# Metaformer layer: layer norm, gated circular convolution, projection, top-2 mixture of experts

A Trainium2 kernel in raw Bass, and a series of changes to it. Each change is traced through the code, then its result is given.

The kernel takes the images two at a time and works through each pair in blocks of `R = 4` rows. In the first phase the sync engine loads blocks into the four slots of `xin`, vector computes moments, gpsimd the reciprocal root, and scalar and vector normalise into the two slots of `xc`. Scalar then copies `xc` to the high f16 half of `XN`, while vector (`DVE_LO = 2` rows) and gpsimd (the rest) write the low half. After halo copies the tensor engine convolves each channel with `circ`, and a second blockwise phase projects, normalises again, routes and sums the experts. The engines run independently and are ordered against one another by semaphores, whose counts in the blockwise phases follow the block number n.

## The inputs

The reference program's inputs, by name, type and shape:

~~~text
x: float32 [4, 128, 128, 128]
L0_conv_A_kernel: float32 [128, 7, 7]
L0_conv_B_kernel: float32 [128, 7, 7]
L0_conv_gate_A_kernel: float32 [128, 7, 7]
L0_conv_gate_B_kernel: float32 [128, 7, 7]
L0_conv_W_out: float32 [128, 128]
L0_conv_b_out: float32 [128]
L0_ffn_router_w: float32 [128, 8]
L0_ffn_router_b: float32 [8]
L0_ffn_expert_w: float32 [8, 128, 128]
L0_ffn_expert_b: float32 [8, 128]
~~~

## The kernel

This version passes the check below. Parts that the changes do not touch are left out, as marked.

~~~python
import concourse.bass as bass
from concourse import mybir
from contextlib import ExitStack
def metaformer_layer(nc, x, A_kernel, B_kernel, gate_A_kernel, gate_B_kernel, W_out, b_out,
                     router_w, router_b, expert_w, expert_b, out):
    f32, f16, bf16 = mybir.dt.float32, mybir.dt.float16, mybir.dt.bfloat16
    i32, u32 = mybir.dt.int32, mybir.dt.uint32
    ALU = mybir.AluOpType
    ACT = mybir.ActivationFunctionType
    AX = mybir.AxisListType.X
    NB, H, W, C = x.shape
    E = router_w.shape[1]
    KS = A_kernel.shape[1]
    RAD = KS // 2
    STEPS = 8
    PAIR = 2
    PAIRS = NB // PAIR
    R = 4
    QI = H // R
    Q = PAIR * QI
    HP = H + 2 * RAD
    NT = 2 * KS * 2
    SPAN = 16
    DIAG = 2 * (SPAN - 1 + RAD) + 1
    MID = SPAN - 1 + RAD
    GRP = 2
    KSC = 256.0
    EPS_SCAN, EPS1, EPS2 = 1e-6, 1e-6, 1e-5
    F0 = 1.0 - 2.0 ** -STEPS
    CW = 2 * KS - 1
    CR = NB * CW
    HALF = E // 2
    LN_EXP_SET = 6
    DVE_LN = 1
    DVE_LO = 2
    def dve_rows(k):
        return R - 1 if k % 2 == 0 else R
# ... lines 38 to 40 left out
    with ctx:
        def sb(name, shape, dt):
            return ctx.enter_context(nc.sbuf_tensor(name, shape, dt))
        def pb(name, shape, dt):
            return ctx.enter_context(nc.psum_tensor(name, shape, dt))
        def sem(name):
            return ctx.enter_context(nc.semaphore(name))
        XN = sb("XN", [128, C, PAIR * HP, 2], f16)
        circ = sb("circ", [128, 2 * GRP, W, NT], f16)
        xin = sb("xin", [128, 4, R, C], f32)
        xc = sb("xc", [128, 2, R, C], f32)
        hT = sb("hT", [128, R, W], f32)
        x1 = xin
        xTh = sb("xTh", [128, 2, R, W], f16)
        xTl = sb("xTl", [128, 2, R, W], f16)
# ... lines 56 to 66 left out
        rwl = sb("rwl", [128, E], f16)
        ones3 = sb("ones3", [128, 128], bf16)
        brow = sb("brow", [128, C], bf16)
        bblk = sb("bblk", [96, R, C], f16)
        rb4 = sb("rb4", [128, R, E], f32)
        iota8 = sb("iota8", [128, R, E], f32)
        mhalf = sb("mhalf", [128, 16], f32)
        epst = sb("epst", [128, 2, R], f32)
        NSC = 5
        GB, BB, EW, RW, EB = range(NSC)
        pw2 = sb("pw2", [128, NSC], f32)
        inv = sb("inv", [128, NSC], f32)
        sc = sb("sc", [128, 12], f32)
        KAP, IKAP, NSG, SBV, ISE, SR, SEB, KWE = range(8)
        stats = sb("stats", [128, 2, R, 6], f32)
        mv = sb("mv", [128, 4, R, 2], f32)
        ve = sb("ve", [128, 2, R], f32)
        rstd = sb("rstd", [128, 2, R], f32)
        lg = sb("lg", [128, R, E], f32)
        mx = sb("mx", [128, R, 8], f32)
        mi = sb("mi", [128, R, 8], u32)
        oh1 = sb("oh1", [128, R, E], f32)
        oh2 = sb("oh2", [128, R, E], f32)
        gap = sb("gap", [128, R], f32)
        eg2 = sb("eg2", [128, R], f32)
        wden = sb("wden", [128, R], f32)
        w1 = sb("w1", [128, R], f32)
        w2 = sb("w2", [128, R], f32)
        wt1 = sb("wt1", [128, R, E], f32)
        wt2 = sb("wt2", [128, R, E], f32)
        wsel = sb("wsel", [128, 2, R, E], f32)
        nmr = sb("nmr", [128, 2, R], f32)
        wscl = sb("wscl", [128, R * E], f32)
        wcat = sb("wcat", [128, 3, R * E], f16)
        wTs = sb("wTs", [96, 128], f16)
        def ytmp(n):
            return ys[:, n * 512:(n + 1) * 512].rearrange("p (s n) -> p s n", s=2)
        t_eg, t_rs, t_v, t_relu, t_l, t_hp = [ytmp(n) for n in range(6)]
        xnf = XN[:, :, :, :].rearrange("p c r l -> p (c r l)").bitcast(f32)
        used = [0]
        def tmp(n):
            used[0] += n
            return xnf[:, used[0] - n:used[0]]
# ... lines 110 to 134 left out
        NCV = 3
# ... lines 136 to 138 left out
        PT = pb("PT", [128, R, W], f32)
        PX = pb("PX", [128, R, W], f32)
        PW = pb("PW", [128, R, C], f32)
        PM = pb("PM", [128, 512], f32)
        PY = [pb(f"PY{i}", [128, 512], f32) for i in range(4)]
        PR = PM[:, 0:R * E]
        PWT = PM[0:96, 256:256 + 64].bitcast(f16)
        tbl = nc.dram_tensor("circulant_table", [C, DIAG, NT], f16).ap()
        fixed = nc.dram_tensor("corner_rows", [CR, KS, C], f32).ap()
# ... lines 148 to 225 left out
        block = ctx.enter_context(nc.Block())
        def loop(eng, a, b, step, body, peel=False):
            if peel or b - a <= step:
                for k in range(min(step, b - a)):
                    body(a, k)
                a += step
            if a >= b:
                return
            assert (b - a) % step == 0
            with eng.Fori(0, (b - a) // step, 1) as turn:
                for k in range(step):
                    body(turn * step + a, k)
        def wait_pos(eng, s, value, at_least_one):
            if at_least_one:
                eng.wait_ge(s, value)
        NW_IN = 4 + 3 + 12 + 1 + 1
        PARTS = ((0, CW // 2, H - CW // 2), (CW // 2, CW - CW // 2, 0))
        @block.sync
        def _(sp):
# ... lines 245 to 248 left out
            sp.dma_start(w_raw, W_out).then_inc(weights_in, 16)
            sp.wait_ge(zeroed, 1)
            for part in range(3):
                for r in range(R):
                    at = (part * R + r) * E
                    sp.dma_start(eb_raw[at:at + E, r], expert_b).then_inc(weights_in, 16)
            sp.dma_start(brf[0:1, :], b_out.rearrange("(o c) -> o c", o=1)).then_inc(weights_in, 16)
            rb_src = bass.AP(tensor=router_b.tensor, offset=0, ap=[[0, 128], [0, R], [1, E]])
            sp.dma_start(rb4[:, :, :], rb_src).then_inc(weights_in, 16)
            for b in range(NB):
                for ph, nh, h0 in PARTS:
                    for pw, nw, w0 in PARTS:
                        at = b * CW + ph
                        sp.dma_start(cx[at:at + nh, pw:pw + nw],
                                     x[b, h0:h0 + nh, w0:w0 + nw, :]).then_inc(corner_in, 16)
            sp.wait_ge(setup_v, S_TABLE)
            sp.dma_start(tbl, table).then_inc(table_out, 16)
            sp.wait_ge(setup_v, S_B3)
            for k in range(3):
                sp.dma_start(brow[k:k + 1, :], b3[0:1, k]).then_inc(brow_in, 16)
            sp.wait_ge(setup_v, S_CFIX)
            sp.dma_start(fixed, cfix[0:CR]).then_inc(fixed_out, 16)
            sp.wait_ge(table_out, 16)
            sp.wait_ge(fixed_out, 16)
            sp.wait_ge(zeroed, 4)
            parts = [0]
            for pair in range(PAIRS):
                n0, m0 = pair * Q, pair * C
                def ln_load(q, k):
                    if not (pair == 0 and isinstance(q, int) and q + k < 4):
                        sp.wait_ge(ln_xa, q + (n0 + k - 3))
                        sp.wait_ge(ln_xc, q + (n0 + k - 3))
                    sp.dma_start(xin[:, k % 4], xt[:, bass.ds((q + (n0 + k)) * R, R), :])\
                      .then_inc(x_in[k % 4], 16)
                if pair:
                    sp.wait_ge(acc_ready, n0)
                loop(sp, 0, 4, 4, ln_load)
                loop(sp, 4, Q, 4, ln_load)
                def circ_load(c, k):
                    slot, g = GRP * k, GRP * k
                    if not (pair == 0 and isinstance(c, int)):
                        sp.wait_ge(conv_done, c + (m0 + g - GRP))
                    def band(p0, w0, w1, wrap=0):
                        v0, v1 = W - w1, W - w0
                        diag = v0 + p0 - (W - 1) + wrap
                        src = bass.AP(tensor=tbl.tensor, offset=(c + g) * (DIAG * NT) + (MID + diag) * NT,
                                      ap=[[NT, SPAN], [DIAG * NT, GRP], [1, (v1 - v0) * NT]])
                        dst = circ[p0:p0 + SPAN, slot:slot + GRP, v0:v1, :].rearrange("p c w n -> p c (w n)")
                        sp.dma_start(dst, src).then_inc(circ_in[k], 16)
                    for p0 in range(0, W, SPAN):
# ... lines 299 to 306 left out
                def x2_load(q, k, first, last):
                    n = q + (n0 + k)
                    slot = k % 4
                    dst = xin[:, slot]
                    src = xt[:, bass.ds(n * R, R), :]
                    if not (first or last):
                        sp.dma_start(dst, src).then_inc(x2_in[slot], 16)
# ... lines 314 to 319 left out
                    r0, r1, f0 = rows
                    sp.dma_start(xin[0:RAD + 1, slot, r0:r1],
                                 fixed[f0:f0 + r1 - r0, RAD:KS].rearrange("r w c -> w r c"))\
                      .then_inc(x2_part, 16)
                    parts[0] += 1
                    sp.wait_ge(x2_part, 16 * parts[0])
                    sp.dma_start(xin[W - RAD:W, slot, r0:r1],
                                 fixed[f0:f0 + r1 - r0, 0:RAD].rearrange("r w c -> w r c"))\
                      .then_inc(x2_in[slot], 16)
                def ahead(q, k, first=False, last=False):
                    sp.wait_ge(acc_ready, q + (n0 + k + 1))
                    x2_load(q, k + 4, first, last)
                def store(q, k):
                    n = q + (n0 + k)
                    sp.wait_ge(out_ready, n + 1)
                    sp.dma_start(ot[:, bass.ds(n * R, R), :], outs[:, k % 2]).then_inc(out_sent[k % 2], 16)
                def both(q, k):
                    ahead(q, k)
                    store(q, k)
                sp.wait_ge(ln_hi, n0 + Q)
                for q in range(4):
                    x2_load(0, q, q == 0, False)
                loop(sp, 0, QI - 8, 4, both)
                for q in range(QI - 8, QI):
                    ahead(0, q, q + 4 == QI, q + 4 == QI - 1)
                    store(0, q)
                loop(sp, QI, Q - 8, 4, both)
                for q in range(Q - 8, Q):
                    if q + 4 < Q:
                        ahead(0, q, False, q + 4 == Q - 1)
                    store(0, q)
            for k in range(2):
                sp.wait_ge(out_sent[k], 16 * PAIRS * Q // 2)
        @block.gpsimd
        def _(g):
            g.memset(eb_raw, 0.0).then_inc(zeroed, 1)
            g.memset(table, 0.0).then_inc(zeroed, 1)
            g.memset(brow[:, :], 0.0).then_inc(zeroed, 1)
            g.memset(ones3[:, :], 1.0)
            g.memset(onesf, 1.0)
            g.memset(mhalf[:, :], -0.5)
            g.memset(epst[:, 0], EPS1)
            g.memset(epst[:, 1], EPS2)
            for e in range(E):
                g.memset(iota8[:, :, e:e + 1], float(e))
            g.memset(w_abs, 0.0)
            g.memset(identf[:, :], 0.0)
            g.memset(mirror[:, :], 0.0)
            g.memset(ident[:, :], 0.0).then_inc(consts, 1)
            g.wait_ge(consts, 1)
            g.affine_select(out=mirror[:, :], in_=mirror[:, :], compare_op=ALU.not_equal, fill=1.0,
                            base=-127, pattern=[[1, 128]], channel_multiplier=1).then_inc(consts, 1)
            for m in (identf, ident):
                g.affine_select(out=m[:, :], in_=m[:, :], compare_op=ALU.not_equal, fill=1.0,
                                base=0, pattern=[[-1, 128]], channel_multiplier=1).then_inc(consts, 1)
            g.memset(circ[:, :, :, :], 0.0).then_inc(zeroed, 1)
            g.wait_ge(setup_v, S_CVE)
            g.tensor_tensor(crs[0:CR], cve[0:CR], mhalf[0:CR, 0:CW], ALU.pow).then_inc(setup_g, 1)
            for pair in range(PAIRS):
                n0, m0 = pair * Q, pair * C
                def ln_root(q, k):
                    n = q + (n0 + k)
                    g.wait_ge(ln_ve, n + 1)
                    wait_pos(g, ln_xa, n - 1, not (isinstance(q, int) and n < 2))
                    wait_pos(g, ln_xc, n - 1, not (isinstance(q, int) and n < 2))
                    g.tensor_tensor(rstd[:, k % 2], ve[:, k % 2], mhalf[:, 0:R], ALU.pow).then_inc(ln_rstd, 1)
                def ln_low(q, k):
                    n = q + (n0 + k)
                    g.wait_ge(ln_hi, n + 1)
                    at = (q + k) * R + ((q + k) // QI) * (2 * RAD) + RAD
                    view = XN[:, :, bass.ds(at + DVE_LO, R - DVE_LO), :]
                    g.tensor_tensor(view[:, :, :, 1], xc[:, k % 2, DVE_LO:R].rearrange("p r c -> p c r"),
                                    view[:, :, :, 0], ALU.subtract).then_inc(ln_lo, 1)
                def ln_both(q, k):
                    ln_root(q, k + 2)
                    ln_low(q, k)
                if pair:
                    g.wait_ge(xc2_ready, n0)
                ln_root(0, 0)
                ln_root(0, 1)
                loop(g, 0, Q - 4, 4, ln_both, pair == 0)
                for k in range(Q - 4, Q - 2):
                    ln_both(0, k)
                ln_low(0, Q - 2)
                ln_low(0, Q - 1)
                g.wait_ge(ln_lo, n0 + Q)
                g.wait_ge(ln_lod, n0 + Q)
                xi = XN[:, :, :, :].rearrange("p c (b r) l -> p c b (r l)", b=PAIR).bitcast(i32)
                for b in range(PAIR):
                    g.tensor_copy(xi[:, :, b, 0:RAD], xi[:, :, b, H:H + RAD]).then_inc(halo, 1)
                    g.tensor_copy(xi[:, :, b, H + RAD:HP], xi[:, :, b, RAD:2 * RAD]).then_inc(halo, 1)
                def h_low(c, k):
                    m = c + (m0 + k)
                    g.wait_ge(h_hi, m + 1)
                    view = XN[:, bass.ds(c + k, 1), :, :].rearrange("p o (b r) l -> p (o b) r l", b=PAIR)
                    g.tensor_tensor(view[:, :, RAD:RAD + H, 1],
                                    t_hp[:, k % 2].rearrange("p (b r) -> p b r", b=PAIR),
                                    view[:, :, RAD:RAD + H, 0], ALU.subtract).then_inc(h_lo, 1)
                loop(g, 0, C, 2, h_low)
                def root2(q, k):
                    n = q + (n0 + k)
                    g.wait_ge(ag2, n + 1)
                    g.tensor_tensor(ve[:, k % 2], mv[:, k % 2, :, 1], epst[:, 1], ALU.add)\
                     .then_inc(ve2, 1)
                    g.wait_ge(ve2, n + 1)
                    g.tensor_tensor(rstd[:, k % 2], ve[:, k % 2], mhalf[:, 0:R], ALU.pow).then_inc(rstd2, 1)
                def spread(q, k):
                    n = q + (n0 + k)
                    s = k % 2
                    g.wait_ge(w2_ready, n + 1)
                    g.tensor_tensor(wt1[:, :, :], oh1[:, :, :],
                                    w1[:, :].unsqueeze(2).broadcast_to([128, R, E]), ALU.mult).then_inc(wt_ready, 1)
                    g.tensor_tensor(wt2[:, :, :], oh2[:, :, :],
                                    w2[:, :].unsqueeze(2).broadcast_to([128, R, E]), ALU.mult).then_inc(wt_ready, 1)
                    g.wait_ge(wt_ready, 2 * n + 2)
                    wait_pos(g, acc_ready, n - 1, not (isinstance(q, int) and n < 2))
                    g.tensor_tensor(wsel[:, s], wt1[:, :, :], wt2[:, :, :], ALU.add).then_inc(w_ready, 1)
                def spread_low(q, k):
                    n = q + (n0 + k)
                    g.wait_ge(wh_ready, n + 1)
                    g.tensor_tensor(wcat[:, 1], wscl[:, :], wcat[:, 0], ALU.subtract).then_inc(wcat_ready, 1)
                def sum_row(q, k, r):
# ... lines 442 to 444 left out
                    if r >= dve_rows(k):
                        g.tensor_tensor(yr[:, 0:512], yr[:, 0:512], yr[:, 512:1024], ALU.add).then_inc(sum_8, 1)
                        count = n // 2 if isinstance(n, int) else (q + n0) // 2 + k // 2
                        g.wait_ge(sum_8, count + 1)
                    g.tensor_tensor(yr[:, 0:256], yr[:, 0:256], yr[:, 256:512], ALU.add).then_inc(sum_a, 1)
                    g.wait_ge(sum_a, n * R + r + 1)
                    wait_pos(g, out_ready, n, not (isinstance(q, int) and n < 1))
                    g.tensor_tensor(ysum[:, r], yr[:, 0:128], yr[:, 128:256], ALU.add).then_inc(sum_b, 1)
                def final(q, k):
                    n = q + (n0 + k)
                    g.wait_ge(sum_b, R * n + R)
                    g.wait_ge(acc_ready, n + 1)
                    g.tensor_tensor(outs[:, k % 2], acc[:, k % 2], ysum[:, :, :], ALU.add).then_inc(out_ready, 1)
                def step(t, k, a3, a2, a1, a0):
                    if a0:
# ... lines 460 to 472 left out
                for k in (-3, -2, -1):
                    step(0, k, True, k > -3, k > -2, False)
                loop(g, 0, Q - 4, 4, lambda t, k: step(t, k, True, True, True, True), pair == 0)
                for k in range(Q - 4, Q):
                    step(0, k, k + 3 < Q, k + 2 < Q, k + 1 < Q, True)
        @block.scalar
        def _(a):
# ... lines 480 to 482 left out
            def corner(src, dst, func, **kw):
                a.activation(dst, src, func, **kw).then_inc(setup_a, 1)
# ... lines 485 to 491 left out
            corner(flat[0], ctm[0], ACT.Exp, scale=-1.0)
            corner(flat[1], ctm[1], ACT.Exp, scale=-1.0)
            a.wait_ge(setup_v, S_CVAL)
            corner(ctm[2], ctm[4], ACT.Abs)
            corner(ctm[3], ctm[6], ACT.Exp)
            a.wait_ge(setup_a, A_ABS)
            corner(ctm[4], ctm[5], ACT.Exp, scale=-1.0)
            a.wait_ge(setup_a, A_EXPN)
            corner(ctm[5], ctm[7], ACT.Ln, bias=1.0)
            for pair in range(PAIRS):
                n0, m0 = pair * Q, pair * C
                def ln_high(q, k):
                    n = q + (n0 + k)
                    a.wait_ge(nmr_ready, n + 1)
                    wait_pos(a, ln_lo, n - 1, not (isinstance(q, int) and n < 2))
                    wait_pos(a, ln_lod, n - 1, not (isinstance(q, int) and n < 2))
                    for r in range(DVE_LN, R):
                        ins = a.activation(xc[:, k % 2, r], xin[:, k % 4, r], ACT.Identity,
                                           scale=rstd[:, k % 2, r:r + 1], bias=nmr[:, k % 2, r:r + 1])
                    ins.then_inc(ln_xa, 1)
                    a.wait_ge(ln_xc, n + 1)
                    a.wait_ge(ln_xa, n + 1)
                    at = (q + k) * R + ((q + k) // QI) * (2 * RAD) + RAD
                    a.activation(XN[:, :, bass.ds(at, R), 0], xc[:, k % 2].rearrange("p r c -> p c r"),
                                 ACT.Copy).then_inc(ln_hi, 1)
                loop(a, 0, Q, 4, ln_high, pair == 0)
                def gate(c, k):
                    m = c + (m0 + k)
                    a.wait_ge(conv_done, m + 1)
                    wait_pos(a, gate_rec, m - 1, not (isinstance(c, int) and m < 2))
                    a.activation(t_eg[:, k % 2], PY[k % 4][:, 0:256], ACT.Exp,
                                 scale=sc[:, NSG:NSG + 1]).then_inc(gate_exp, 1)
# ... lines 524 to 533 left out
                def conv_end(c, k):
                    gate(c, k + 1)
                    softplus_log(c, k)
                gate(0, 0)
                loop(a, 0, C - 4, 4, conv_end, pair == 0)
                for k in range(C - 4, C - 1):
                    conv_end(0, k)
                softplus_log(0, C - 1)
                def h_copy(q, k):
                    n = q + (n0 + k)
                    a.wait_ge(t1_done, n + 1)
                    wait_pos(a, wout_done, n, not (isinstance(q, int) and n < 1))
                    a.activation(hT[:, :, :], PT[:, :, :], ACT.Copy).then_inc(hT_ready, 1)
                def x_high(q, k):
                    n = q + (n0 + k)
                    a.wait_ge(t2_done, n + 1)
                    wait_pos(a, moe_done, (n - 1) * R, not (isinstance(q, int) and n < 2))
                    a.activation(xTh[:, k % 2], PX[:, :, :], ACT.Copy).then_inc(xTh_ready, 1)
                def w_copy(q, k):
                    n = q + (n0 + k)
                    a.wait_ge(wT_done, n + 1)
                    wait_pos(a, pb_done, n, not (isinstance(q, int) and n < 1))
                    a.activation(wTs[:, :], PWT, ACT.Copy).then_inc(wTs_ready, 1)
# ... lines 557 to 568 left out
                def normalise(q, k):
                    n = q + (n0 + k)
                    a.wait_ge(nmr2, n + 1)
                    wait_pos(a, t2_done, n - 1, not (isinstance(q, int) and n < 2))
                    for r in range(R):
                        ins = a.activation(xc[:, k % 2, r], x1[:, k % 4, r], ACT.Identity,
                                           scale=rstd[:, k % 2, r:r + 1], bias=nmr[:, k % 2, r:r + 1])
                    ins.then_inc(xc2_ready, 1)
                def w_parts(q, k):
                    n = q + (n0 + k)
                    a.wait_ge(w_ready, n + 1)
                    wait_pos(a, wT_done, n, not (isinstance(q, int) and n < 1))
                    a.activation(wscl[:, :], wsel[:, k % 2].rearrange("p r e -> p (r e)"), ACT.Copy,
                                 scale=sc[:, KWE:KWE + 1]).then_inc(wscl_ready, 1)
                    a.wait_ge(wscl_ready, n + 1)
                    a.activation(wcat[:, 0:3:2], wscl[:, :].unsqueeze(1).broadcast_to([128, 2, R * E]),
                                 ACT.Copy).then_inc(wh_ready, 1)
                def gap_exp(q, k):
                    n = q + (n0 + k)
                    a.wait_ge(gap_ready, n + 1)
                    a.activation(eg2[:, :], gap[:, :], ACT.Exp).then_inc(e_ready, 1)
# ... lines 590 to 608 left out
                for k in (-3, -2, -1):
                    step(0, k, True, k > -3, k > -2, False)
                loop(a, 0, Q - 4, 4, lambda t, k: step(t, k, True, True, True, True), pair == 0)
                for k in range(Q - 4, Q):
                    step(0, k, k + 3 < Q, k + 2 < Q, k + 1 < Q, True)
        @block.vector
        def _(v):
            done = [0]
            def setup(ins):
                done[0] += 1
                ins.then_inc(setup_v, 1)
                v.wait_ge(setup_v, done[0])
            def after(name):
                assert done[0] == SETUP[name], (name, done[0])
            v.wait_ge(weights_in, 16 * NW_IN)
            v.wait_ge(consts, 4)
            v.wait_ge(zeroed, 3)
            for col, src in ((GB, kraw[:, 0]), (BB, kraw[:, 1])):
                setup(v.tensor_reduce(w_abs[:, col:col + 1], src.rearrange("p i j -> p (i j)"), AX, ALU.max,
                                      apply_absolute_value=True))
            setup(v.tensor_reduce(w_abs[:, EW:EW + 1], we_raw.rearrange("p e c -> p (e c)"), AX, ALU.max,
                                  apply_absolute_value=True))
            setup(v.tensor_reduce(w_abs[:, RW:RW + 1], rw_raw, AX, ALU.max, apply_absolute_value=True))
            setup(v.tensor_reduce(w_abs[0:96, EB:EB + 1], eb_raw[0:96].rearrange("p r c -> p (r c)"), AX,
                                  ALU.max, apply_absolute_value=True))
            after("ABS")
            v.wait_ge(setup_p, P_ABST)
            setup(v.tensor_reduce(colmax[0:NSC], PM[0:NSC, 0:128], AX, ALU.max))
            setup(v.tensor_scalar(diag5[0:NSC], identf[0:NSC, 0:NSC], colmax[0:NSC, 0:1], None, ALU.mult))
            after("DIAG")
            v.wait_ge(setup_p, P_MAX)
            setup(v.tensor_scalar(pw2[:, :], PM[:, 128:128 + NSC], 2.0 ** -60, None, ALU.max))
            setup(v.tensor_scalar(pw2[:, :].bitcast(i32), pw2[:, :].bitcast(i32), 0x7F800000, None,
                                  ALU.bitwise_and))
            setup(v.reciprocal(inv[:, :], pw2[:, :]))
            def scale(dst, src, *ops):
                (o1, v1), (o2, v2) = ops if len(ops) == 2 else (ops[0], (None, None))
                if o2 is None:
                    setup(v.tensor_scalar(sc[:, dst:dst + 1], src, v1, None, o1))
                else:
                    setup(v.tensor_scalar(sc[:, dst:dst + 1], src, v1, v2, o1, o2))
            WS = 1.0 / KSC
# ... lines 651 to 702 left out
            L = CR - 2 * RAD
# ... lines 704 to 715 left out
            for k in range(2):
                setup(v.tensor_scalar(ctm[k], ctm[k], 1.0, None, ALU.add))
                setup(v.reciprocal(ctm[k], ctm[k]))
            setup(v.tensor_tensor(ctm[2], ccv[:, 2].rearrange("p w r -> p (w r)"), ctm[0], ALU.mult))
# ... lines 720 to 728 left out
            setup(v.scalar_tensor_tensor(out=ctm[0], in0=ctm[2], scalar=0.0, in1=ctm[7], op0=ALU.max,
                                         op1=ALU.add))
            setup(v.tensor_scalar(ctm[6], ctm[6], 1.0, None, ALU.add))
            setup(v.reciprocal(ctm[1], ctm[6]))
            setup(v.tensor_scalar(ctm[2], ctm[1], -1.0, 1.0, ALU.mult, ALU.add))
            power = ctm[1]
            free = [ctm[4], ctm[5]]
            terms = 1
            while terms < STEPS:
                setup(v.scalar_tensor_tensor(out=ctm[2], in0=power, scalar=1.0, in1=ctm[2], op0=ALU.add,
                                             op1=ALU.mult))
                terms *= 2
                if terms < STEPS:
                    nxt = free.pop(0)
                    setup(v.tensor_tensor(nxt, power, power, ALU.mult))
                    power = nxt
            setup(v.tensor_scalar(ctm[2], ctm[2], -F0, None, ALU.add))
            setup(v.scalar_tensor_tensor(out=ctm[3], in0=ctm[0], scalar=EPS_SCAN, in1=ctm[2], op0=ALU.add,
                                         op1=ALU.mult))
            after("CDELTA")
            v.wait_ge(setup_p, P_CW)
            for half, bank in ((0, PY[0]), (1, PY[1])):
                lo, hi = (0, 4) if half == 0 else (4, KS)
                setup(v.tensor_tensor(cfix[0:CR, lo:hi], cx[0:CR, RAD + lo:RAD + hi],
                                      bank[0:CR, 0:(hi - lo) * C].rearrange("p (w c) -> p w c", c=C), ALU.add))
            after("CFIX")
            for pair in range(PAIRS):
                n0, m0 = pair * Q, pair * C
                def ln_stat(q, k):
                    n = q + (n0 + k)
                    nd = n // 4 if isinstance(n, int) else (q + n0) // 4 + k // 4
                    v.wait_ge(x_in[k % 4], nd * 16 + 16)
                    for r in range(R):
                        ins = v.bn_stats(stats[:, k % 2, r], xin[:, k % 4, r])
                    ins.then_inc(ln_stats, 1)
                def ln_moments(q, k):
                    for r in range(R):
                        ins = v.bn_aggr(mv[:, k % 4, r], stats[:, k % 2, r])
                    ins.then_inc(ln_aggr, 1)
                def ln_eps(q, k):
                    n = q + (n0 + k)
                    v.wait_ge(ln_aggr, n + 1)
                    wait_pos(v, ln_rstd, n - 1, not (isinstance(q, int) and n < 2))
                    v.tensor_scalar(ve[:, k % 2], mv[:, k % 4, :, 1], EPS1, None, ALU.add).then_inc(ln_ve, 1)
                def ln_apply(q, k, ahead):
                    n = q + (n0 + k)
                    v.wait_ge(ln_rstd, n + 1)
                    wait_pos(v, ln_xa, n - 1, not (isinstance(q, int) and n < 2))
                    v.scalar_tensor_tensor(out=nmr[:, k % 2], in0=mv[:, k % 4, :, 0], scalar=-1.0,
                                           in1=rstd[:, k % 2], op0=ALU.mult, op1=ALU.mult)\
                     .then_inc(nmr_ready, 1)
                    wait_pos(v, ln_lo, n - 1, not (isinstance(q, int) and n < 2))
                    wait_pos(v, ln_lod, n - 1, not (isinstance(q, int) and n < 2))
                    if ahead:
                        v.wait_ge(ln_stats, q + (n0 + k + 3))
                    for r in range(DVE_LN):
                        ins = v.tensor_scalar(xc[:, k % 2, r], xin[:, k % 4, r], mv[:, k % 4, r, 0:1],
                                              rstd[:, k % 2, r:r + 1], ALU.subtract, ALU.mult)
                    ins.then_inc(ln_xc, 1)
                def ln_low(q, k):
                    n = q + (n0 + k)
                    v.wait_ge(ln_hi, n + 1)
                    at = (q + k) * R + ((q + k) // QI) * (2 * RAD) + RAD
                    view = XN[:, :, bass.ds(at, DVE_LO), :]
                    v.tensor_tensor(view[:, :, :, 1], xc[:, k % 2, 0:DVE_LO].rearrange("p r c -> p c r"),
                                    view[:, :, :, 0], ALU.subtract).then_inc(ln_lod, 1)
                def ln_step(q, k, ahead, behind):
                    if ahead:
                        ln_stat(q, k + 2)
                    ln_apply(q, k, ahead)
                    if ahead:
                        ln_moments(q, k + 2)
                    if behind:
                        ln_low(q, k - 1)
                    if ahead:
                        ln_eps(q, k + 2)
                if pair == 0:
                    v.wait_ge(fixed_out, 16)
                    v.wait_ge(brow_in, 48)
# ... lines 808 to 813 left out
                for k in range(4):
                    ln_step(0, k, True, k > 0)
                loop(v, 4, Q - 4, 4, lambda q, k: ln_step(q, k, True, True))
                for k in range(Q - 4, Q):
                    ln_step(0, k, k + 2 < Q, True)
                ln_low(0, Q - 1)
                def value(c, k):
                    m = c + (m0 + k)
                    s = k % 2
                    v.wait_ge(gate_exp, m + 1)
                    v.tensor_scalar(t_eg[:, s], t_eg[:, s], 1.0, None, ALU.add).then_inc(gate_den, 1)
                    v.wait_ge(gate_den, m + 1)
                    v.reciprocal(t_rs[:, s], t_eg[:, s]).then_inc(gate_rec, 1)
# ... lines 827 to 833 left out
                def finish(c, k):
# ... lines 835 to 839 left out
                    v.scalar_tensor_tensor(out=t_hp[:, s], in0=t_l[:, s], scalar=sc[:, KAP:KAP + 1],
                                           in1=t_relu[:, s], op0=ALU.mult, op1=ALU.add).then_inc(h_sum, 1)
                    v.wait_ge(h_sum, m + 1)
                    view = XN[:, bass.ds(c + k, 1), :, :].rearrange("p o (b r) l -> p (o b) r l", b=PAIR)
                    v.tensor_copy(view[:, :, RAD:RAD + H, 0],
                                  t_hp[:, s].rearrange("p (b r) -> p b r", b=PAIR)).then_inc(h_hi, 1)
                def conv_end(c, k):
                    value(c, k + 1)
                    finish(c, k)
# ... lines 849 to 853 left out
                def residual(q, k):
                    n = q + (n0 + k)
                    nd = n // 4 if isinstance(n, int) else (q + n0) // 4 + k // 4
                    v.wait_ge(wout_done, n + 1)
                    v.wait_ge(x2_in[k % 4], nd * 16 + 16)
                    v.scalar_tensor_tensor(out=x1[:, k % 4], in0=PW[:, :, :], scalar=sc[:, IKAP:IKAP + 1],
                                           in1=xin[:, k % 4], op0=ALU.mult, op1=ALU.add).then_inc(x1_ready, 1)
                def stat(q, k, r):
                    if r == 0:
                        v.wait_ge(x1_ready, q + (n0 + k + 1))
                    ins = v.bn_stats(stats[:, k % 2, r], x1[:, k % 4, r])
                    if r == R - 1:
                        ins.then_inc(st2, 1)
                def moments(q, k):
                    for r in range(R):
                        ins = v.bn_aggr(mv[:, k % 2, r], stats[:, k % 2, r])
                    ins.then_inc(ag2, 1)
                def mean_root(q, k):
                    n = q + (n0 + k)
                    v.wait_ge(rstd2, n + 1)
                    wait_pos(v, xc2_ready, n - 1, not (isinstance(q, int) and n < 2))
                    v.scalar_tensor_tensor(out=nmr[:, k % 2], in0=mv[:, k % 2, :, 0], scalar=-1.0,
                                           in1=rstd[:, k % 2], op0=ALU.mult, op1=ALU.mult).then_inc(nmr2, 1)
                def x_low(q, k):
                    n = q + (n0 + k)
                    v.wait_ge(xTh_ready, n + 1)
                    v.tensor_tensor(xTl[:, k % 2], PX[:, :, :], xTh[:, k % 2], ALU.subtract)\
                     .then_inc(xTl_ready, 1)
                def route(q, k):
                    n = q + (n0 + k)
                    v.wait_ge(router_done, n + 1)
                    v.scalar_tensor_tensor(out=lg[:, :, :].rearrange("p r e -> p (r e)"), in0=PR,
                                           scalar=sc[:, SR:SR + 1],
                                           in1=rb4[:, :, :].rearrange("p r e -> p (r e)"),
                                           op0=ALU.mult, op1=ALU.add).then_inc(lg_ready, 1)
                def largest(q, k):
                    for r in range(R):
                        ins = v.max(mx[:, r], lg[:, r])
                    ins.then_inc(mx_ready, 1)
                def places(q, k):
                    n = q + (n0 + k)
                    v.wait_ge(mx_ready, n + 1)
                    v.tensor_tensor(gap[:, :], mx[:, :, 1], mx[:, :, 0], ALU.subtract).then_inc(gap_ready, 1)
                    for r in range(R):
                        ins = v.max_index(mi[:, r], mx[:, r], lg[:, r])
                    ins.then_inc(mi_ready, 1)
                def one_hot(q, k):
                    n = q + (n0 + k)
                    v.wait_ge(mi_ready, n + 1)
                    wait_pos(v, wt_ready, 2 * n, not (isinstance(q, int) and n < 1))
                    for o, j in ((oh1, 0), (oh2, 1)):
                        ins = v.tensor_tensor(o[:, :, :], iota8[:, :, :],
                                              mi[:, :, j:j + 1].broadcast_to([128, R, E]), ALU.is_equal)
                    ins.then_inc(oh_ready, 1)
                def denominator(q, k):
                    n = q + (n0 + k)
                    v.wait_ge(e_ready, n + 1)
                    v.tensor_scalar(wden[:, :], eg2[:, :], 1.0, sc[:, ISE:ISE + 1], ALU.add, ALU.mult)\
                     .then_inc(wden_ready, 1)
                def first_share(q, k):
                    v.wait_ge(wden_ready, q + (n0 + k + 1))
                    v.reciprocal(w1[:, :], wden[:, :]).then_inc(w1_ready, 1)
                def second_share(q, k):
                    v.wait_ge(w1_ready, q + (n0 + k + 1))
                    v.tensor_tensor(w2[:, :], eg2[:, :], w1[:, :], ALU.mult).then_inc(w2_ready, 1)
                def weigh(q, k, r, e):
# ... lines 920 to 934 left out
                    v.scalar_tensor_tensor(out=acc[:, k % 2, r], in0=py[:, e * C:(e + 1) * C],
                                           scalar=wsel[:, k % 2, r, e:e + 1],
                                           in1=acc[:, k % 2, r] if e else x1[:, k % 4, r],
                                           op0=ALU.mult, op1=ALU.add).then_inc(dve_part, 1)
                def bias(q, k):
                    n = q + (n0 + k)
# ... lines 941 to 949 left out
                    v.scalar_tensor_tensor(out=acc[:, k % 2, 0:rows], in0=PW[:, 0:rows],
                                           scalar=sc[:, SEB:SEB + 1], in1=acc[:, k % 2, 0:rows],
                                           op0=ALU.mult, op1=ALU.add).then_inc(acc_ready, 1)
                def step(t, k, a3, a2, a1, a0):
                    if a0:
# ... lines 955 to 1017 left out
        def _(p):
# ... lines 1019 to 1038 left out
            for pair in range(PAIRS):
                n0, m0 = pair * Q, pair * C
                def conv(c, k):
# ... lines 1042 to 1053 left out
                    ins.then_inc(conv_done, 1)
                p.wait_ge(halo, 2 * PAIR * (pair + 1))
                if pair == 0:
                    p.wait_ge(setup_v, S_CFIX)
# ... lines 1058 to 1061 left out
                def turn_h(q, k):
                    n = q + (n0 + k)
                    wait_pos(p, hT_ready, n, not (isinstance(q, int) and n < 1))
                    at = (q + k) * R + ((q + k) // QI) * (2 * RAD) + RAD
                    for r in range(R):
                        for part in range(2):
                            src = XN[:, :, bass.ds(at + r, 1), part].rearrange("p c o -> p (c o)")
                            ins = p.matmul(PT[:, r], src, mirror[:, :], start=part == 0, stop=part == 1)
                    ins.then_inc(t1_done, 1)
                def project(q, k):
                    n = q + (n0 + k)
                    p.wait_ge(hT_ready, n + 1)
                    wait_pos(p, x1_ready, n, not (isinstance(q, int) and n < 1))
                    wait_pos(p, acc_ready, n - 2, not (isinstance(q, int) and n < 3))
                    for r in range(R):
                        p.matmul(PW[:, r], ones3[:, :], brow[:, :], start=True, stop=False)
                        ins = p.matmul(PW[:, r], hT[:, r], wf[:, :], start=False, stop=True)
                    ins.then_inc(wout_done, 1)
                def turn_x(q, k):
                    n = q + (n0 + k)
                    p.wait_ge(xc2_ready, n + 1)
                    wait_pos(p, xTl_ready, n, not (isinstance(q, int) and n < 1))
                    for r in range(R):
                        ins = p.transpose(PX[:, r], xc[:, k % 2, r], identf[:, :])
                    ins.then_inc(t2_done, 1)
# ... lines 1087 to 1096 left out
                def turn_w(q, k, ahead):
                    n = q + (n0 + k)
                    p.wait_ge(wcat_ready, n + 1)
                    p.wait_ge(lg_ready, n + 1 + ahead)
                    p.transpose(PWT, wcat[:, :, :].rearrange("p k e -> p (k e)"), ident[:, :]).then_inc(wT_done, 1)
                def bias(q, k, ahead):
                    n = q + (n0 + k)
                    p.wait_ge(wTs_ready, n + 1)
                    p.wait_ge(x1_ready, n + 1 + ahead)
                    p.matmul(PW[:, :, :], wTs[:, :], bblk[:, :, :], start=True, stop=True).then_inc(pb_done, 1)
# ... lines 1107 to 1154 left out
SETUP = {"ABS": 5, "DIAG": 7, "TABLE": 24, "B3": 42, "CVE": 45, "CXN": 46, "CCONV": 96, "CVAL": 103,
         "CDELTA": 114, "CFIX": 116}
S_ABS, S_DIAG, S_TABLE, S_B3, S_CVE, S_CXN, S_CCONV, S_CVAL, S_CDELTA, S_CFIX = SETUP.values()
P_ABST, P_MAX, P_COLSUM, P_CXT, P_CW = 1, 2, 3, 4, 5
A_CXT, A_GATES, A_ABS, A_EXPN, A_LN = 2, 4, 6, 7, 8
_INS = ["x", "L0_conv_A_kernel", "L0_conv_B_kernel", "L0_conv_gate_A_kernel", "L0_conv_gate_B_kernel",
        "L0_conv_W_out", "L0_conv_b_out", "L0_ffn_router_w", "L0_ffn_router_b", "L0_ffn_expert_w",
        "L0_ffn_expert_b"]
def kernel(**inputs):
# ... lines 1164 to 1169 left out
    for name in _INS:
        a = _np.ascontiguousarray(inputs[name])
        arrays[f"in_{name}_dram"] = a
        args.append(nc.dram_tensor(f"in_{name}_dram", a.shape, _mybir.dt.from_np(a.dtype),
                                   kind="ExternalInput").ap())
    args.append(nc.dram_tensor("out_dram", inputs["x"].shape, _mybir.dt.float32, kind="ExternalOutput").ap())
# ... lines 1176 to 1179 left out
~~~

## The check

Each version is built for the chip and then run in the instruction-level simulator with its race detector on. The run must end, and the outputs must be finite and agree with the reference within bounds. A version can fail by a data race (a PSUM bank conflict among them), a semaphore race, a deadlock, NaN or inf, wrong values, a read of memory that it has not written, or a refusal by the build. The simulator fills memory that was never written with NaN and refuses most reads of bytes that still belong to an earlier tile.

## Change 1, to the kernel above

~~~diff
--- before.py
+++ after.py
@@ -276,8 +276,7 @@
                 n0, m0 = pair * Q, pair * C
                 def ln_load(q, k):
                     if not (pair == 0 and isinstance(q, int) and q + k < 4):
-                        sp.wait_ge(ln_xa, q + (n0 + k - 3))
-                        sp.wait_ge(ln_xc, q + (n0 + k - 3))
+                        sp.wait_ge(ln_hi, q + (n0 + k - 3))
                     sp.dma_start(xin[:, k % 4], xt[:, bass.ds((q + (n0 + k)) * R, R), :])\
                       .then_inc(x_in[k % 4], 16)
                 if pair:
@@ -354,6 +353,7 @@
         def _(g):
             g.memset(eb_raw, 0.0).then_inc(zeroed, 1)
             g.memset(table, 0.0).then_inc(zeroed, 1)
+            g.memset(circ[:, :, :, :], 0.0).then_inc(zeroed, 1)
             g.memset(brow[:, :], 0.0).then_inc(zeroed, 1)
             g.memset(ones3[:, :], 1.0)
             g.memset(onesf, 1.0)
~~~

The change makes `ln_load` wait on `ln_hi` in place of `ln_xa` and `ln_xc`, and adds an earlier memset of `circ` that also increments `zeroed`. Two things are to be checked: whether `ln_hi` at that count covers every read of the `xin` slot being reloaded, and whether every memset of `brow` and `circ` is ordered before the DMAs that write those buffers, given the `zeroed` thresholds.

`ln_load` for block n fills a slot of `xin` last used by block n-4, and now waits for `ln_hi` at n-3, the scalar copy of block n-4. In `ln_high` that copy stands behind waits for `ln_xc` and `ln_xa` at the same count, so vector's row 0 and scalar's rows 1 to 3 have been read. The `bn_stats` reads precede row 0's instruction on vector. That copy needs loads only up to block n-2, all issued earlier, so no circle forms.

`zeroed` now counts `eb_raw`, `table`, `circ`, `brow`, `circ`. The two memsets of `circ` are ordered by `g.wait_ge(consts, 1)`, which stands between them and is signalled by the `ident` memset, issued behind the first. Vector's wait for 3 stops short of `brow`, but `v.wait_ge(consts, 4)` is signalled by a later gpsimd instruction. Each Q7 core is in order, and by the Trainium skill (GPSIMD Engine Reference) an instruction completes when all eight cores are done. `brow` is thus cleared before `S_B3`. Sync's wait for 4 stops short of the second `circ` memset. `circ_load` is defined behind both load loops, whose loads from block 4 on wait for `ln_hi`. That needs `ln_rstd`, which gpsimd's `ln_root` signals behind that memset.

Verdict: it passes the check.

Result: the version passed the check.

## Change 2, to the kernel above

~~~diff
--- before.py
+++ after.py
@@ -396,14 +396,10 @@
                 if pair:
                     g.wait_ge(xc2_ready, n0)
                 ln_root(0, 0)
-                ln_root(0, 1)
-                loop(g, 0, Q - 4, 4, ln_both, pair == 0)
-                for k in range(Q - 4, Q - 2):
-                    ln_both(0, k)
-                ln_low(0, Q - 2)
+                loop(g, 0, Q - 2, 2, ln_both)
+                ln_both(0, Q - 2)
                 ln_low(0, Q - 1)
                 g.wait_ge(ln_lo, n0 + Q)
-                g.wait_ge(ln_lod, n0 + Q)
                 xi = XN[:, :, :, :].rearrange("p c (b r) l -> p c b (r l)", b=PAIR).bitcast(i32)
                 for b in range(PAIR):
                     g.tensor_copy(xi[:, :, b, 0:RAD], xi[:, :, b, H:H + RAD]).then_inc(halo, 1)
~~~

The change rearranges the gpsimd calls of `ln_root`, `ln_both` and `ln_low` around a two-step loop, and drops the wait on `ln_lod` before the halo copies. Two things are to be checked: whether `ln_root` runs exactly once for each block whose `ln_ve` is signalled, and whether the vector `ln_low` writes to `XN` are complete before the halo copies read those rows.

`ln_root(0, 0)` serves block 0. `ln_both` calls `ln_root(q, k + 2)`, so the loop over 0 to Q - 2 serves blocks 2 to Q - 1, and `ln_both(0, Q - 2)` asks for block Q, which is not in the pair. Block 1 has no call. The second `ln_root` is that of block 2. It waits for `ln_ve` at 3 and for `ln_xa` and `ln_xc` at 1, all of which block 0's step and `ln_high` supply. It writes `rstd[:, 0]` again and brings `ln_rstd` to 2.

Vector's `ln_apply` for block 1 waits for `ln_rstd` at 2 and goes on. Its `nmr` instruction takes `in1=rstd[:, 1]`. The first writer of that slot is block 3's `ln_root`, which needs `ln_ve` at 4, and vector's `ln_eps` for block 3 stands behind this very `ln_apply`. The slot is read unwritten.

The halo copies hold a second fault: `ln_lo` counts gpsimd's `ln_low` only, so vector's last writes to `XN` are not ordered before them. They come after all blocks, so block 1 is met first.

Verdict: it reads memory that it has not written, or goes out of bounds.

Result: the version read memory that it had not written, or went out of bounds.

~~~text
RuntimeError: Attempt to read data for sbuf tensor rstd (id: 37) accessed memory that's uninitialized
~~~

## Change 3, to the kernel above

~~~diff
--- before.py
+++ after.py
@@ -778,7 +778,6 @@
                                            in1=rstd[:, k % 2], op0=ALU.mult, op1=ALU.mult)\
                      .then_inc(nmr_ready, 1)
                     wait_pos(v, ln_lo, n - 1, not (isinstance(q, int) and n < 2))
-                    wait_pos(v, ln_lod, n - 1, not (isinstance(q, int) and n < 2))
                     if ahead:
                         v.wait_ge(ln_stats, q + (n0 + k + 3))
                     for r in range(DVE_LN):
~~~

The change removes the wait on `ln_lod` that stands in the vector block's `ln_apply` before it writes `xc`. Two things are to be checked: whether the vector `ln_low` read of an `xc` slot is ordered before `ln_apply` rewrites row 0 of that slot two blocks later, and whether the remaining wait on `ln_lo` covers the scalar copy's read of that row.

Vector's `ln_low` for block n-2 reads rows 0 and 1 of an `xc` slot in step n-1, and `ln_apply` for block n writes row 0 of that slot. While `ahead` holds, the `ln_stats` wait asks for the `bn_stats` of block n+2, issued behind that `ln_low`, so it covers the read. At k = Q - 2, `k + 2 < Q` is false and this wait is skipped. Step Q - 3 issued `ln_moments(0, Q - 1)`, `ln_low(0, Q - 4)` and `ln_eps(0, Q - 1)`. The `ln_aggr` wait in `ln_eps` reaches only the `ln_moments`, one place ahead of `ln_low`. The `ln_rstd` wait traces back to `ln_eps` in step Q - 4, earlier still. The write of `xc[:, 0, 0]` races with the read of block Q - 4.

The `ln_lo` wait asks for gpsimd's `ln_low` of block n-2, which itself waited for `ln_hi`, so the scalar copy is covered. On a chip the strict FIFO puts two vector instructions between read and write, so no harm is expected; the check's rule is what breaks.

Verdict: it fails with a data race.

Result: the version failed with a data race.

~~~text
RaceCondition: Single-core race (core 0)
WRITE(xc) without proper synchronization with prior op READ(xc) which is DVE instruction #1013, but this WRITE is only synchronized with DVE instructions through #1012.
Prior Instruction I-4720 : DVE TensorTensor wait:S[ln_hi]>=61 out=[dt.float16@XN_set+499:[[68608, 128], [536, 128], [2, 2]]] in=[dt.float32@xc_set:[[1024, 128], [1, 128], [128, 2]], dt.float16@XN_set+498:[[68608, 128], [536, 128], [2, 2]]] op=AluOpType.subtract  update:S[ln_lod]++1
[cut]
~~~

## Change 4, to the kernel above

~~~diff
--- before.py
+++ after.py
@@ -379,19 +379,20 @@
                 n0, m0 = pair * Q, pair * C
                 def ln_root(q, k):
                     n = q + (n0 + k)
+                    g.wait_ge(ln_aggr, n + 1)
+                    g.tensor_tensor(ve[:, k % 2], mv[:, k % 2, :, 1], epst[:, 0], ALU.add)\
+                     .then_inc(ln_ve, 1)
                     g.wait_ge(ln_ve, n + 1)
-                    wait_pos(g, ln_xa, n - 1, not (isinstance(q, int) and n < 2))
-                    wait_pos(g, ln_xc, n - 1, not (isinstance(q, int) and n < 2))
                     g.tensor_tensor(rstd[:, k % 2], ve[:, k % 2], mhalf[:, 0:R], ALU.pow).then_inc(ln_rstd, 1)
                 def ln_low(q, k):
                     n = q + (n0 + k)
                     g.wait_ge(ln_hi, n + 1)
                     at = (q + k) * R + ((q + k) // QI) * (2 * RAD) + RAD
-                    view = XN[:, :, bass.ds(at + DVE_LO, R - DVE_LO), :]
-                    g.tensor_tensor(view[:, :, :, 1], xc[:, k % 2, DVE_LO:R].rearrange("p r c -> p c r"),
+                    view = XN[:, :, bass.ds(at, R), :]
+                    g.tensor_tensor(view[:, :, :, 1], xc[:, k % 2].rearrange("p r c -> p c r"),
                                     view[:, :, :, 0], ALU.subtract).then_inc(ln_lo, 1)
                 def ln_both(q, k):
-                    ln_root(q, k + 2)
+                    ln_root(q, k + 1)
                     ln_low(q, k)
                 if pair:
                     g.wait_ge(xc2_ready, n0)
~~~

The change has gpsimd's `ln_root` compute `ve` from `mv` itself without waiting on `ln_xa` and `ln_xc`, widens its `ln_low` to all `R` rows, and makes `ln_both` call `ln_root` one block ahead. Two things are to be checked: whether `ln_root` runs exactly once per block, and whether `mv` and `ve` hold that block's variance whenever `ln_root` reads them.

`ln_root(0, 0)` and `ln_root(0, 1)` stand ahead of the loop. `ln_both` now calls `ln_root(q, k + 1)` for k from 0 to Q - 3, which is blocks 1 to Q - 2. Block 1 is served twice and block Q - 1 never. That is a fault, but `ln_root(0, 0)` is issued before either shows.

Vector's `ln_eps` still writes `ve[:, k % 2]` behind `v.wait_ge(ln_aggr, n + 1)`. The new `ln_root` writes the same slot behind `g.wait_ge(ln_aggr, n + 1)`. For block 0 both thresholds are 1, reached by the last `bn_aggr` of block 0. `ln_eps` itself waits for that `bn_aggr`, so it stands behind it, and gpsimd's wait covers the `bn_aggr` but not the write by `ln_eps`. The wait on `ln_ve` comes after gpsimd's write, too late to order it. Two engines write `ve[:, 0]` unordered: a data race.

At block 2 a further fault follows: `ln_moments` fills `mv[:, k % 4]`, slot 2, while `ln_root` reads `mv[:, k % 2]`, slot 0. Block 0 precedes it.

Verdict: it fails with a data race.

Result: the version failed with a data race.

~~~text
RaceCondition: Single-core race (core 0)
WRITE(ve) without proper synchronization with prior op WRITE(ve) which is DVE instruction #262, but this WRITE is only synchronized with DVE instructions through #261.
Prior Instruction I-4392 : DVE TensorScalarPtr wait:S[ln_aggr]>=1 out=[dt.float32@ve_set:[[8, 128], [1, 4]]] in=[dt.float32@mv_set+1:[[32, 128], [2, 4]], 0.000001] op0=AluOpType.add reverse0=False op1=AluOpType.bypass reverse1=False apply_transpose=False is_tensor_scalar_addr=False is_scalar_tensor_tensor=False is_tensor_tensor_scan=False negate_second_output=False  update:S[ln_ve]++1
Current Instruction I-944 :  PL TensorTensor wait:S[ln_aggr]>=1 out=[dt.float32@ve_set:[[8, 128], [1, 4]]] in=[dt.float32@mv_set+1:[[32, 128], [2, 4]], dt.float32@epst_set:[[8, 128], [1, 4]]] op=AluOpType.add  update:S[ln_ve]++1
~~~

## Change 5, to the kernel above

~~~diff
--- before.py
+++ after.py
@@ -79,7 +79,7 @@
         sc = sb("sc", [128, 12], f32)
         KAP, IKAP, NSG, SBV, ISE, SR, SEB, KWE = range(8)
         stats = sb("stats", [128, 2, R, 6], f32)
-        mv = sb("mv", [128, 4, R, 2], f32)
+        mv = sb("mv", [128, 2, R, 2], f32)
         ve = sb("ve", [128, 2, R], f32)
         rstd = sb("rstd", [128, 2, R], f32)
         lg = sb("lg", [128, R, E], f32)
@@ -763,18 +763,18 @@
                     ins.then_inc(ln_stats, 1)
                 def ln_moments(q, k):
                     for r in range(R):
-                        ins = v.bn_aggr(mv[:, k % 4, r], stats[:, k % 2, r])
+                        ins = v.bn_aggr(mv[:, k % 2, r], stats[:, k % 2, r])
                     ins.then_inc(ln_aggr, 1)
                 def ln_eps(q, k):
                     n = q + (n0 + k)
                     v.wait_ge(ln_aggr, n + 1)
                     wait_pos(v, ln_rstd, n - 1, not (isinstance(q, int) and n < 2))
-                    v.tensor_scalar(ve[:, k % 2], mv[:, k % 4, :, 1], EPS1, None, ALU.add).then_inc(ln_ve, 1)
+                    v.tensor_scalar(ve[:, k % 2], mv[:, k % 2, :, 1], EPS1, None, ALU.add).then_inc(ln_ve, 1)
                 def ln_apply(q, k, ahead):
                     n = q + (n0 + k)
                     v.wait_ge(ln_rstd, n + 1)
                     wait_pos(v, ln_xa, n - 1, not (isinstance(q, int) and n < 2))
-                    v.scalar_tensor_tensor(out=nmr[:, k % 2], in0=mv[:, k % 4, :, 0], scalar=-1.0,
+                    v.scalar_tensor_tensor(out=nmr[:, k % 2], in0=mv[:, k % 2, :, 0], scalar=-1.0,
                                            in1=rstd[:, k % 2], op0=ALU.mult, op1=ALU.mult)\
                      .then_inc(nmr_ready, 1)
                     wait_pos(v, ln_lo, n - 1, not (isinstance(q, int) and n < 2))
@@ -782,7 +782,7 @@
                     if ahead:
                         v.wait_ge(ln_stats, q + (n0 + k + 3))
                     for r in range(DVE_LN):
-                        ins = v.tensor_scalar(xc[:, k % 2, r], xin[:, k % 4, r], mv[:, k % 4, r, 0:1],
+                        ins = v.tensor_scalar(xc[:, k % 2, r], xin[:, k % 4, r], mv[:, k % 2, r, 0:1],
                                               rstd[:, k % 2, r:r + 1], ALU.subtract, ALU.mult)
                     ins.then_inc(ln_xc, 1)
                 def ln_low(q, k):
~~~

The change shrinks `mv` from four slots to two and indexes it by `k % 2` in `ln_moments`, `ln_eps` and `ln_apply`. Two things are to be checked: whether every read of a slot of `mv` by `ln_apply` is done before `ln_moments` writes that slot two blocks later, and whether `ln_eps` and `root2` each find in their slot the moments of their own block.

`mv` now has two slots, so blocks 0 and 2 share slot 0. Inside `ln_step(0, 0, True, False)` vector issues `ln_stat` for block 2, `ln_apply` for block 0, then `ln_moments` for block 2. The `nmr` instruction of `ln_apply` reads `mv[:, 0, :, 0]`, and the first `bn_aggr` of `ln_moments` writes `mv[:, 0, 0]`. For n = 0 the `wait_pos` lines are skipped. The wait left between them is on `ln_stats` for 3, signalled by the last `bn_stats` of block 2, issued ahead of the `nmr` instruction. It does not cover that read, so the write of slot 0 has a data race with it.

`ln_eps` waits for `ln_aggr` at n + 1 and reads the slot that `ln_moments` has just filled for the same block. `root2` waits for `ag2` at n + 1, signalled by `moments`, which writes the same `mv[:, k % 2]`. Both find their own block's moments.

On a chip the reads lie ahead of the write on vector's strict FIFO queue and are not expected to be harmed. The rule broken is the check's, which asks for a semaphore between them.

Verdict: it fails with a data race.

Result: the version failed with a data race.

~~~text
RaceCondition: Single-core race (core 0)
WRITE(mv) without proper synchronization with prior op READ(mv) which is DVE instruction #276, but this WRITE is only synchronized with DVE instructions through #275.
Prior Instruction I-4411 : DVE TensorScalarPtr wait:S[ln_rstd]>=1 out=[dt.float32@nmr_set:[[8, 128], [1, 4]]] in=[dt.float32@mv_set:[[16, 128], [2, 4]], -1, dt.float32@rstd_set:[[8, 128], [1, 4]]] op0=AluOpType.mult reverse0=False op1=AluOpType.mult reverse1=False apply_transpose=False is_tensor_scalar_addr=False is_scalar_tensor_tensor=True is_tensor_tensor_scan=False negate_second_output=False  update:S[nmr_ready]++1
Current Instruction I-4414 : DVE BNStatsAggregate out=[dt.float32@mv_set:[[16, 128], [1, 2]]] in=[dt.float32@stats_set:[[48, 128], [1, 6]]] 
~~~
